# A change to a kernel

A Trainium2 kernel in raw Bass. Each change is traced through the code before it is run; then its result is given, and at the end why.

## The inputs

The reference program's inputs, by name, type and shape:

~~~text
L0_attn_x: float32 [4, 1024, 256]
L0_attn_Wq: float32 [256, 256]
L0_attn_bq: float32 [256]
L0_attn_Wk: float32 [256, 256]
L0_attn_bk: float32 [256]
L0_attn_Wv: float32 [256, 256]
L0_attn_bv: float32 [256]
L0_attn_Wo: float32 [256, 256]
L0_attn_bo: float32 [256]
L0_ffn_wf: float32 [256, 256]
L0_ffn_uf: float32 [256, 256]
L0_ffn_bf: float32 [256]
L0_ffn_wi: float32 [256, 256]
L0_ffn_ui: float32 [256, 256]
L0_ffn_bi: float32 [256]
L0_ffn_wc: float32 [256, 256]
L0_ffn_uc: float32 [256, 256]
L0_ffn_bc: float32 [256]
L0_ffn_wo: float32 [256, 256]
L0_ffn_uo: float32 [256, 256]
L0_ffn_bo: float32 [256]
L0_ffn_in_c: float32 [256]
L0_c: float32 [4, 256]
L0_wmod: float32 [256, 1536]
~~~

## The kernel

This version passes the check below. Parts that the changes do not touch are left out, as marked.

~~~python
from contextlib import ExitStack
import concourse.bass as bass
from concourse import mybir
F32 = mybir.dt.float32
BF16 = mybir.dt.bfloat16
F32R = mybir.dt.float32r
ALU = mybir.AluOpType
ACT = mybir.ActivationFunctionType
AX = mybir.AxisListType
P = 128
BATCH, L, D = 4, 1024, 256
HEADS = 16
DK = D // HEADS
DT = D // P
TT = L // P
HALF = L // 2
GROUPS = HEADS // 2
KT = L // P
STEPS = GROUPS * KT
LEAD = 13
BANKS = 3
RING = 4
STACK = 3 * DK
ROWS = STACK + 3
TILE = 64
VW = DK + 1
# ... lines 27 to 29 left out
GATES = 3
GATE_RING = 4
WQ, WK, WV, WO, WF, WI, WC, WX, UF, UI, UC = range(11)
BQ, BK, BF, BI, BC, C0 = range(6)
BV, BO, BH = range(3)
SA, CA, SB, CB = range(4)
MOD_COLS = (0, 1, 3, 4)
GA, GB = 2, 5
PRODUCTS = ((0, 0), (0, 1), (1, 0))
PIECES = 2
BLOCKS = [(n, h, qk, product[qk]) for n, product in enumerate(PRODUCTS) for h in range(2) for qk in range(2)]
T_ORDER = ((0, 0), (1, 0), (0, 1), (1, 1))
S_ORDER = ((0, 0), (1, 0), (1, 1), (0, 1))
NORM2_STATS = range(20, 24)
# ... lines 44 to 49 stand in the diff
    return [2 * k, 2 * k + 1]
V_CHUNKS = ((0, 4), (5, 5), (6, 6), (7, 7))
# ... lines 52 to 54 left out
BY_ACT = ("maxT", "oT", "hT", "h2T", "qk", "gate", "mod_rows")
class Phase:
# ... lines 57 to 59 left out
    def __init__(self, b, base, split_base, qkv, post, plan=None):
        self.b, self.base, self.split_base, self.qkv, self.post = b, base, split_base, qkv, post
        self.by_turns = plan is not None
        self.plan = self.of_steps() if plan is None else plan
# ... lines 64 to 72 left out
        self.features = [(name, k) for _, name, k in self.plan if name in FEATURES]
        self.at = {step: (name, k) for step, name, k in self.plan}
    def of_steps(self):
        free = [i for i in range(STEPS) if i % KT not in (2, 4)]
        dense = [(n, k) for n, ks in self.POST + self.QKV + self.FFN for k in ks]
        of_next = [n for n, _ in self.QKV]
        plan = []
# ... lines 80 to 85 stand in the diff
            if self.qkv or hp < GROUPS - 1:
                plan.append((hp * KT + 4, "maxT", hp))
        return sorted(plan)
    def place(self, n):
        if self.b >= 0 or n < BESIDE_SCORES:
            return n % (1 + 2 * BANKS)
        return (2 * BANKS, 0, BANKS + 1, BANKS + 2)[(n - BESIDE_SCORES) % (1 + BANKS)]
# ... lines 93 to 97 left out
    def read(self, name, k):
        who = name in BY_ACT
        return self.base[who] + self.order[name, k][who] + 1
# ... lines 101 to 103 left out
        return self.base[0] + self.size[0], self.base[1] + self.size[1]
def planned(*parts):
# ... lines 106 to 112 stand in the diff
               ("gate", range(9, 12)), ("pre", [2, 3]), ("fin", [2, 3]))
def phases():
    before = Phase(-1, (0, 0), 0, True, False, PROLOGUE)
    first = Phase(0, before.end(), 4, True, False)
    start, one = first.end(), Phase(1, (0, 0), 0, True, True)
# ... lines 118 to 123 left out
    after = Phase(BATCH, last.end(), last.split_base + len(last.features), False, True, TAIL)
    return before, first, mid, last, after
def freed(m, n):
    before = 4 * STEPS - 1
# ... lines 128 to 133 left out
def adaln_layer(nc, x, w_all, cols_in, rows_in, cT, wmod_in, pieces, x1_spill, pre_spill, out):
    ctx = ExitStack()
    with ctx:
        def sb(name, shape, dt=F32):
            return ctx.enter_context(nc.sbuf_tensor(name, shape, dt))[:]
        def pb(name, shape, dt=F32):
            return ctx.enter_context(nc.psum_tensor(name, shape, dt))[:]
        def sem(name):
            return ctx.enter_context(nc.semaphore(name))
# ... lines 143 to 146 left out
        w_hi = sb("w_hi", [P, 11, DT, D], F32R)
        w_lo = sb("w_lo", [P, 11, DT, D], F32R)
        uo = sb("uo", [P, DT, D])
        cols = sb("cols", [P, 6, DT])
        rows = sb("rows", [P, 3, D])
        xn = sb("xn", [P, TT, D])
        x1 = sb("x1", [P, TT, D])
        o_tok = sb("o_tok", [P, TT, D])
        f_hi = sb("f_hi", [P, DT, L], F32R)
        f_lo = sb("f_lo", [P, DT, L], F32R)
        cell = sb("cell", [P, DT, L])
        cell_hi = sb("cell_hi", [P, DT, HALF], F32R)
        cell_lo = sb("cell_lo", [P, DT, HALF], F32R)
        cell_sum = sb("cell_sum", [P, DT, HALF])
        gates = sb("gates", [P, GATE_RING, HALF])
# ... lines 162 to 164 left out
        pre = attn
        o_raw = sb("o_raw", [P, HALF])
        inv_sum = sb("inv_sum", [P, 4, 4])
        max_half = sb("max_half", [P, 2, 2 * TT * 2])
        neg_max = sb("neg_max", [P, 2, TT])
        max_rest = sb("max_rest", [P, 2, TT])
        max_parts = sb("max_parts", [P, 2, 3, TT], BF16)
        max_rows = sb("max_rows", [6 * TT, P], F32R)
        cs = sb("cs", [P, DT, BATCH])
# ... lines 174 to 179 stand in the diff
        mean_var = sb("mean_var", [P, 2, TT, 2])
        var_eps = sb("var_eps", [P, 2, TT])
        rstd = sb("rstd", [P, 2, TT])
        minus_half = sb("minus_half", [P, TT])
        ident = sb("ident", [P, P])
        ident_bf = sb("ident_bf", [P, P], BF16)
        wmod = probs.rearrange("p a h l -> p (a h l)")[:, 0:DT * 6 * D].rearrange("p (t n) -> p t n", t=DT)
        silu_wide = probs.rearrange("p a h l -> p (a h l)")[:, DT * 6 * D:].rearrange(
# ... lines 188 to 191 left out
        stack_raw = stack.bitcast(F32)
# ... lines 193 to 205 left out
        qkv_in = sem("qkv_in")
        rest_in = sem("rest_in")
# ... lines 208 to 214 stand in the diff
        ones = sem("ones")
        silu_seq = sem("silu_seq")
        biases_ready = sem("biases_ready")
# ... lines 218 to 223 stand in the diff
        gate_rows = sem("gate_rows")
        mod_ready = sem("mod_ready")
# ... lines 226 to 236 left out
        dve_read = sem("dve_read")
        sums_inverted = sem("sums_inverted")
        stack_in = [sem(f"stack_in{s}") for s in range(RING)]
# ... lines 240 to 245 left out
        ln_done = [sem(f"ln_done{n}") for n in range(2)]
        w_split = sem("w_split")
        rounded = sem("rounded")
        split_features = sem("split_features")
        cell_rounded = sem("cell_rounded")
        cell_split = sem("cell_split")
# ... lines 252 to 254 left out
        res_biased = sem("res_biased")
# ... lines 256 to 262 left out
        cell_ready = sem("cell_ready")
        pre_in = sem("pre_in")
        x1_in = [sem(f"x1_in{n}") for n in range(2)]
        last_tanh = sem("last_tanh")
# ... lines 267 to 274 stand in the diff
            return stack[TILE * h:TILE * (h + 1), slot, 0, :]
        def k_of(slot, h):
            return stack[TILE * h:TILE * (h + 1), slot, 1, :]
        def head_rows(h, r, n, slot, qk):
            return stack_raw[TILE * h + r:TILE * h + r + n, slot, qk, :]
# ... lines 280 to 292 left out
        def _(pe):
            mm = nc.tensor.matmul
# ... lines 295 to 329 left out
            def project_features(dst, et, operands):
                for hi, lo, u in operands:
                    for dt in range(DT):
                        w1, w2 = w_hi[:, u, dt, et * P:(et + 1) * P], w_lo[:, u, dt, et * P:(et + 1) * P]
                        begin, end = (u, dt) == (operands[0][2], 0), (u, dt) == (operands[-1][2], DT - 1)
                        mm(dst, w1, hi[:, dt, :], start=begin, stop=False)
                        mm(dst, w1, lo[:, dt, :], start=False, stop=False)
                        one = mm(dst, w2, hi[:, dt, :], start=False, stop=end)
                return one
# ... lines 339 to 353 left out
            def wait_read(ph, name, k):
                pe.wait_ge(act_read if name in BY_ACT else dve_read, ph.read(name, k))
            def fill(ph, name, k):
# ... lines 357 to 360 left out
                elif (name, k) in ph.beside[:1]:
                    pe.wait_ge(scores_used, 4 * STEPS * BATCH)
                elif not ph.by_turns and n >= back:
                    wait_read(ph, *ph.plan[n - back][1:])
                elif n == 0:
                    wait_past(pe, act_read, ph.base[1])
                    wait_past(pe, dve_read, ph.base[0])
                dst = bank(ph, name, k)
                if name == "norm":
                    pe.wait_ge(acc_used, GROUPS * ph.b + k)
                    for c in range(4):
# ... lines 372 to 378 stand in the diff
                    if ph.by_turns:
                        wait_read(ph, "norm", 0)
                    one = transpose_tokens(dst, o_tok, k)
                elif name == "hT":
                    pe.wait_ge(ln_done[0], 2 * (ph.b + 1) + k // 2 + 1)
                    one = transpose_tokens(dst, xn, k)
                elif name == "h2T":
                    pe.wait_ge(ln_done[1], 2 * (ph.b - 1) + k // 2 + 1)
                    one = transpose_tokens(dst, xn, k)
                elif name == "qk":
                    th = k % 2
                    pe.wait_ge(split_features, ph.split("hT", 2 * th + 1))
                    half = slice(th * HALF, (th + 1) * HALF)
                    one = project_features(dst, k // 4, [(f_hi[:, :, half], f_lo[:, :, half], WQ + k // 2 % 2)])
                elif name == "v":
                    pe.wait_ge(split_features, ph.split("hT", 2 * (k // 2) + 1))
                    one = project_tokens(dst, WV, k)
                elif name == "wo":
                    pe.wait_ge(split_features, ph.split("oT", 2 * (k // 2) + 1))
                    one = project_tokens(dst, WO, k)
# ... lines 399 to 408 stand in the diff
                elif name == "fin":
                    pe.wait_ge(cell_ready, 2 * BATCH + k // 2 + 1)
                    for c in range(2):
                        for dt in range(DT):
                            one = mm(by_token(dst)[:, c, :], cell[:, dt, (2 * k + c) * P:(2 * k + c + 1) * P],
                                     uo[:, dt, :], start=(dt == 0), stop=(dt == DT - 1))
                elif name == "modT":
                    for m in (2 * k, 2 * k + 1):
                        for dt in range(DT):
                            for kt in range(DT):
                                c0 = MOD_COLS[m] * D + dt * P
                                o = (m * DT + dt) * BATCH
                                one = mm(dst[:, o:o + BATCH], wmod[:, kt, c0:c0 + P], silu[:, kt, :],
                                         start=(kt == 0), stop=(kt == DT - 1))
                elif name == "mod_rows":
                    for c in range(2):
                        for kt in range(DT):
                            col = (GA, GB)[k // 2] * D
                            one = mm(by_token(dst)[:, c, :], silu_wide[:, kt, 2 * (k % 2) + c, :],
# ... lines 428 to 446 left out
            pe.wait_ge(silu_ready, 1)
            pe.wait_ge(mod_in, 16)
            for _, name, k in before.plan[:BESIDE_SCORES]:
                if (name, k) == ("qk", 0):
# ... lines 451 to 476 stand in the diff
            pe.wait_ge(scores_used, 32 * GROUPS * BATCH)
            for _, name, k in after.plan:
                fill(after, name, k)
        @block.scalar
        def _(act):
            run = nc.scalar.activation
            def exponentials(ph, i):
                step = STEPS * ph.b + i
                wait_past(act, pv_done, step - 1)
                for n, (h, qh) in enumerate(T_ORDER):
                    m = 4 * i + n
                    act.wait_ge(scoresT_full, 4 * STEPS * ph.b + m + 1)
                    run(probs[:, i % 2, h, qh * HALF:(qh + 1) * HALF], scoresT[m % BANKS],
                        ACT.Exp).then_inc(exp_done, 1)
            def evacuate_output(ph, k):
                act.wait_ge(pv_done, STEPS * ph.b + KT * k)
                nc.scalar.copy(o_raw[:, :], acc[:, :]).then_inc(acc_used, 1)
            def evacuate(ph, name, k):
# ... lines 495 to 497 left out
                src = bank(ph, name, k)
                th, dt = divmod(k, 2)
                half = slice(th * HALF, (th + 1) * HALF)
                if name == "maxT":
                    wait_past(act, max_loaded, 32 * (GROUPS * ph.b + k + 1))
                    nc.scalar.copy(max_rows[:, :], src.bitcast(BF16)[0:6 * TT, 0:P]).then_inc(act_read, 1)
                elif name in FEATURES:
# ... lines 505 to 508 left out
                        wait_past(act, split_done, qk_before(ph, name))
                    if name == "oT":
# ... lines 511 to 517 stand in the diff
                    n, which, et = k, k // 2 % 2, k // 4
                    if n >= 2:
# ... lines 520 to 522 left out
                    run(whole[:, n % 2, :], src, ACT.Identity,
                        bias=cols[:, BQ + which, et:et + 1],
                        scale=1.0 if which else SCALE).then_inc(act_read, 1)
                elif name == "mod_rows":
                    b0 = 2 * (k % 2)
                    nc.scalar.copy(mod_rows[:, k // 2, b0:b0 + 2, :], by_token(src)).then_inc(act_read, 1)
                elif name == "gate":
                    et, gate = k // 3 % 2, k % 3
                    if k == 0:
# ... lines 532 to 538 stand in the diff
                    exponentials(ph, i)
                    if i % KT == 0 and (prior or i):
# ... lines 541 to 544 left out
            run(cs_tanh[:, :, :], cs[:, :, :], ACT.Tanh, scale=0.5).then_inc(cs_tanhed, 1)
            act.wait_ge(qkv_in, 16)
            lo, hi, src = raw[0]
            nc.scalar.copy(w_hi[:, lo:hi, :, :].rearrange("p u t d -> p (u t d)"), src).then_inc(w_rounded, 1)
            act.wait_ge(mod_seq, 1)
            act.wait_ge(biases_ready, 1)
            for _, name, k in before.plan:
                evacuate(before, name, k)
                if (name, k) == ("qk", 3):
# ... lines 554 to 556 left out
                    for block, h, qk, part in BLOCKS:
                        if qk == 0:
# ... lines 559 to 565 stand in the diff
            for _, name, k in after.plan:
                evacuate(after, name, k)
                if name == "fin":
                    act.wait_ge(dve_read, after.read("fin", k))
                    r = result[k]
                    run(r[:, :, :, :], r[:, :, :, :], ACT.Tanh).then_inc(last_tanh, 1)
        @block.vector
        def _(dve):
            v = nc.vector
            def maximum(ph, i, n):
# ... lines 576 to 578 left out
                dve.wait_ge(scores_full, 4 * (STEPS * ph.b + LEAD) + m + 1)
                col = (TT * h + kt) * 2 + kh
                v.tensor_reduce(max_half[:, hp % 2, col:col + 1], scores[m % BANKS][:, :], AX.X,
                                ALU.max).then_inc(scores_used, 1)
            def split_maxima(ph, hp, stage):
# ... lines 584 to 588 left out
                elif stage == 1:
# ... lines 590 to 593 left out
                    v.tensor_tensor(max_rest[:, :, :], neg_max[:, :, :], max_parts[:, :, 0, :],
                                    ALU.subtract).then_inc(max_seq, 1)
                else:
# ... lines 597 to 599 left out
                    v.tensor_tensor(max_parts[:, :, 2, :], max_rest[:, :, :], max_parts[:, :, 1, :],
                                    ALU.subtract).then_inc(max_split, 1)
            def norm_stats(which, src, tiles):
                for n in tiles:
                    one = v.bn_stats(stats[:, which, n, :], src[:, n, :])
                if tiles[-1] % 4 == 3:
# ... lines 606 to 612 stand in the diff
                dve.wait_ge(mean_ready[which], 2 * n + th + 1)
                v.tensor_scalar(var_eps[:, which, 4 * th:4 * th + 4], mean_var[:, which, 4 * th:4 * th + 4, 1], EPS,
                                None, ALU.add).then_inc(var_ready[which], 1)
            def norm_apply(which, n, src, tiles):
                dve.wait_ge(rstd_ready[which], 2 * n + tiles[0] // 4 + 1)
                for t in tiles:
                    one = v.tensor_scalar(xn[:, t, :], src[:, t, :], mean_var[:, which, t, 0:1],
                                          rstd[:, which, t:t + 1], ALU.subtract, ALU.mult)
                if tiles[-1] % 4 == 3:
                    one.then_inc(ln_done[which], 1)
            def split(ph, k):
                dve.wait_ge(act_read, ph.read("qk", k))
                wait_past(dve, parts_out[k % 2], 16 * (k // 2))
                src, hi, lo = whole[:, k % 2, :], parts[:, k % 2, 0, :], parts[:, k % 2, 1, :]
                v.tensor_copy(hi, src).then_inc(split_seq, 1)
                dve.wait_ge(split_seq, k + 1)
                v.tensor_tensor(lo, src, hi.bitcast(F32), ALU.subtract).then_inc(split_done, 1)
            def split_half_tile(ph, name, k):
                th, dt = divmod(k, 2)
                half = slice(th * HALF, (th + 1) * HALF)
# ... lines 633 to 639 left out
            def keep_cell(ph, n):
                th, et = divmod(n, 2)
                f, _, _ = gate_operands(n)
                dve.wait_ge(act_read, ph.read("gate", 3 * n))
                dve.wait_ge(cell_ready, 2 * ph.b + th)
                v.scalar_tensor_tensor(f, f, 1.0, cell[:, et, th * HALF:(th + 1) * HALF], ALU.add,
                                       ALU.mult).then_inc(gate_seq, 1)
            def sum_gates(ph, n):
                th, et = divmod(n, 2)
                f, i, g = gate_operands(n)
                m = 4 * (ph.b - 1) + n
                dve.wait_ge(act_read, ph.read("gate", 3 * n + 2))
                dve.wait_ge(cell_ready, 2 * ph.b + th)
                v.scalar_tensor_tensor(i, i, 1.0, g, ALU.add, ALU.mult).then_inc(gate_seq, 1)
# ... lines 654 to 663 stand in the diff
                    v.reciprocal(inv_sum[:, :, :], o[:, :, :, DK]).then_inc(sums_inverted, 1)
                    dve.wait_ge(sums_inverted, GROUPS * ph.b + k)
                    for h in range(2):
                        head = 2 * hp + h
                        one = v.tensor_tensor(
# ... lines 669 to 672 left out
                    one.then_inc(dve_read, 1)
                elif name == "v":
                    wait_past(dve, v_in[-1], 16 * (ph.b + 1))
                    bias = rows[:, BV, :].rearrange("p (h d) -> p h d", d=DK).unsqueeze(1).to_broadcast(
                        [P, 2, HEADS, DK])
                    one = v.tensor_tensor(v_heads(v_next, 2 * k, 2)[:, :, :, 0:DK],
# ... lines 679 to 768 left out
            v.scalar_tensor_tensor(silu[:, :, :], cs_tanh[:, :, :], 1.0, cs[:, :, :], ALU.add,
                                   ALU.mult).then_inc(silu_seq, 1)
            dve.wait_ge(silu_seq, 1)
            v.tensor_scalar(silu[:, :, :], silu[:, :, :], 0.5, None, ALU.mult).then_inc(silu_ready, 1)
# ... lines 773 to 778 left out
            dve.wait_ge(columns_in, 16)
            v.tensor_scalar(cols[:, BQ, :], cols[:, BQ, :], SCALE, None, ALU.mult)
# ... lines 781 to 786 stand in the diff
                high, low = (u[:, u1:u2, :, :].rearrange("p u t d -> p (u t d)") for u in (w_hi, w_lo))
                dve.wait_ge(w_rounded, 1)
                v.tensor_tensor(low, part, high.bitcast(F32), ALU.subtract).then_inc(w_split, 1)
            def evacuate_modulation(k):
                dve.wait_ge(full, before.full("modT", k))
                v.tensor_copy(modT[:, 2 * k:2 * k + 2, :, :].rearrange("p m t b -> p (m t b)"),
                              bank(before, "modT", k)[:, 2 * k * DT * BATCH:(2 * k + 2) * DT * BATCH]).then_inc(dve_read, 1)
                dve.wait_ge(dve_read, before.read("modT", k))
                v.tensor_scalar(modT[:, 2 * k + 1, :, :], modT[:, 2 * k + 1, :, :], 1.0, None, ALU.add).then_inc(mod_seq, 1)
# ... lines 796 to 801 stand in the diff
                if (name, k) == ("hT", 3):
                    lower_half_of_weights(WV, WO)
                if (name, k) == ("v", 0):
                    dve.wait_ge(bias_in, 48)
                if name == "v":
# ... lines 807 to 815 stand in the diff
                    split_maxima(before, GROUPS - 1, 0)
                if (hp, kt) == (GROUPS + 1, 1):
                    split_maxima(before, GROUPS - 1, 2)
                for n in range(4):
# ... lines 820 to 830 stand in the diff
                if name == "fin":
                    add_last(k)
                elif name in FEATURES:
# ... lines 834 to 854 left out
        def _(pool):
            g = nc.gpsimd
            def split(ph, k):
# ... lines 858 to 864 stand in the diff
                g.tensor_tensor(lo, src, hi.bitcast(F32), ALU.subtract).then_inc(split_done, 1)
            def split_half_tile(ph, name, k):
# ... lines 867 to 925 stand in the diff
                g.tensor_tensor(rstd[:, which, four], var_eps[:, which, four], minus_half[:, four],
                                ALU.pow).then_inc(rstd_ready[which], 1)
# ... lines 928 to 935 stand in the diff
                two = x1[:, 2 * k:2 * k + 2, :]
                g.tensor_tensor(two, attn[:, k % 2, :, :], two, ALU.add).then_inc(x1_ready, 1)
            def add_residual_last(k):
# ... lines 939 to 941 left out
                g.tensor_tensor(r[:, 2:z, :, :], r[:, 2:z, :, :], x1_chunk[:, k % 2, 2:z], ALU.add)
                g.tensor_tensor(r[:, z, :, :], r[:, z, :, :], x1[:, 2 * k:2 * k + 2, :], ALU.add).then_inc(
# ... lines 944 to 950 stand in the diff
                for i in range(STEPS):
                    name, k = ph.at.get(i, (None, 0))
                    if ph.post and i == 1:
                        bias_residual(ph)
                    if not ph.post and i == PREPARE_POST:
                        pool.wait_ge(rest_in, 48)
                        pool.wait_ge(w_split, 2)
# ... lines 958 to 979 left out
                            pattern=[[-1, P]], channel_multiplier=1)
# ... lines 981 to 1000 stand in the diff
            for _, name, k in after.plan:
                if name == "wo":
                    add_residual(after, k)
                if name == "wo" and k % 2:
                    inverse_deviation(1, BATCH - 1, k // 2)
                if (name, k) == ("gate", 5):
# ... lines 1007 to 1013 left out
        def _(sp):
            def load_stack(ph, hp):
                nb, h3 = (ph.b, hp + 3) if hp + 3 < GROUPS else (ph.b + 1, hp + 3 - GROUPS)
                slot = (hp + 3) % RING
# ... lines 1018 to 1026 stand in the diff
                        continue
                    r = block * DK
                    sp.dma_start(head_rows(h, r, DK, slot, qk), part_of[qk, part, h3, h]).then_inc(stack_in[slot], 16)
            def move_values(c, batch, groups_done):
                lo, hi = V_CHUNKS[c]
                wait_past(sp, pv_done, KT * groups_done)
                a, z = 2 * lo * VW, 2 * (hi + 1) * VW
                sp.dma_start(v_now[:, :, a:z], v_next[:, :, a:z]).then_inc(v_in[c], 16)
            def place_maxima(ph, hp):
                slot = (hp + 1) % RING
                sp.wait_ge(act_read, ph.read("maxT", hp))
                for h in range(2):
                    row, half = TILE * h + STACK, 3 * TT
                    sp.dma_start(stack_raw[row:row + 3, slot, 0, :].rearrange("a (q t) -> a q t", t=P),
                                 max_rows.bitcast(F32)[half * h:half * (h + 1), :]
                                 ).then_inc(max_loaded, 16)
# ... lines 1043 to 1064 stand in the diff
                for t in range(BATCH):
                    if t % 2 == 0:
                        sp.wait_ge(result_ready[t // 2], k + 1)
# ... lines 1068 to 1077 stand in the diff
                    if kt == 5 and (ph.qkv or hp < GROUPS - 1):
# ... lines 1079 to 1085 stand in the diff
                        load_residual(ph)
                    if kt == 0 and (ph.qkv or hp + 3 < GROUPS):
# ... lines 1088 to 1111 left out
            for n in range(3):
                sp.dma_start(rows[:, n, :], rows_in[n].partition_broadcast(P)).then_inc(bias_in, 16)
# ... lines 1114 to 1123 left out
            sp.wait_ge(dve_read, before.read("v", 3))
            for c in range(3):
                move_values(c, 0, 0)
            for k in range(4, 8):
                store_parts(before, k)
# ... lines 1129 to 1136 stand in the diff
            sp.wait_ge(scoresT_full, 4 * STEPS * BATCH)
            for t in range(BATCH - 1):
# ... lines 1139 to 1142 left out
            sp.wait_ge(pv_done, STEPS * BATCH)
# ... lines 1144 to 1152 left out
def kernel(**inputs):
# ... lines 1154 to 1171 left out
    args = [nc.dram_tensor(f"in_{n}", v.shape, mybir.dt.from_np(v.dtype), kind="ExternalInput").ap() for n, v in arrays.items()]
    args += [nc.dram_tensor("pieces", (BATCH, 2, 3, D, L), BF16, kind="Internal").ap(),
             nc.dram_tensor("x1_spill", (P, BATCH, TT, D), F32, kind="Internal").ap(),
             nc.dram_tensor("pre_spill", (P, BATCH, TT, D), F32, kind="Internal").ap()]
    args.append(nc.dram_tensor("y", (BATCH, L, D), F32, kind="ExternalOutput").ap())
# ... lines 1177 to 1179 left out
~~~

## The check

Each version is built for the chip and then run in the instruction-level simulator with its race detector on. The run must end, and the outputs must be finite and agree with the reference within bounds. A version can fail by a data race, a semaphore race, a deadlock, NaN or inf, wrong values, a read of memory that it has not written, or a refusal by the build. The simulator fills memory that was never written with NaN and refuses most reads of bytes that still belong to an earlier tile.

## Change 1, to the kernel above

~~~diff
--- before.py
+++ after.py
@@ -44,6 +44,7 @@
 NORM2_MOMENTS = range(24, 26)
 NORM2_APPLY = range(28, 32)
 NORM1_APPLY = range(12, 16)
+FIRST_CELL = 60
 PREPARE_POST = 36
 def pair_of_tiles(i, steps):
     k = steps.index(i)
@@ -80,6 +81,8 @@
         for i, (name, k) in zip(free[2:], dense):
             if self.qkv if name in of_next else self.post:
                 plan.append((i, name, k))
+        if not self.post:
+            plan.append((FIRST_CELL, "from_c0", 0))
         for hp in range(GROUPS):
             if self.post or hp:
                 plan.append((hp * KT + 2, "norm", hp))
@@ -106,7 +109,7 @@
     return [(None, name, k) for name, ks in parts for k in ks]
 PROLOGUE = planned(("modT", [0]), ("hT", range(4)), ("qk", range(4)), ("v", range(4)), ("modT", [1]),
                    ("mod_rows", range(4)), ("qk", range(4, 8)), ("maxT", [GROUPS - 1]))
-BESIDE_SCORES = 13
+BESIDE_SCORES = 18
 FIRST_MAXT = STEPS - LEAD + KT + 2
 TAIL = planned(("norm", [0]), ("oT", range(4)), ("wo", range(4)), ("h2T", [0, 1]), ("gate", range(3)),
                ("h2T", [2, 3]), ("gate", range(3, 6)), ("pre", [0, 1]), ("gate", range(6, 9)), ("fin", [0, 1]),
@@ -174,6 +177,7 @@
         cs_tanh = sb("cs_tanh", [P, DT, BATCH])
         silu = sb("silu", [P, DT, BATCH])
         modT = sb("modT", [P, 4, DT, BATCH])
+        first_bias = sb("first_bias", [P, GATES, DT])
         mod_rows = sb("mod_rows", [P, 2, BATCH, D])
         ga_bo = sb("ga_bo", [P, BATCH, D])
         stats = sb("stats", [P, 2, TT, 6])
@@ -208,7 +212,6 @@
         xn_in = sem("xn_in")
         first_xn_in = [sem(f"first_xn_in{n}") for n in range(2)]
         res_in = sem("res_in")
-        waited = sem("waited")
         zeros = sem("zeros")
         consts = sem("consts")
         filled_once = sem("filled_once")
@@ -218,6 +221,7 @@
         bias_in = sem("bias_in")
         columns_in = sem("columns_in")
         w_rounded = sem("w_rounded")
+        rest_rounded = sem("rest_rounded")
         mod_seq = sem("mod_seq")
         cs_tanhed = sem("cs_tanhed")
         silu_ready = sem("silu_ready")
@@ -267,8 +271,6 @@
         last_gated = sem("last_gated")
         result_ready = [sem(f"result_ready{n}") for n in range(2)]
         out_done = [sem(f"out_done{n}") for n in range(2)]
-        def alone(eng):
-            eng.sem_inc(waited, 1)
         block = ctx.enter_context(nc.Block())
         before, first, mid, last, after = phases()
         def q_of(slot, h):
@@ -372,7 +374,6 @@
                         one = nc.tensor.transpose(dst[:, c * P:(c + 1) * P], o_raw[:, c * P:(c + 1) * P], ident[:, :])
                 elif name == "maxT":
                     pe.wait_ge(max_split, GROUPS * ph.b + k + 2)
-                    alone(pe)
                     one = nc.tensor.transpose(dst.bitcast(BF16)[0:6 * TT, 0:P],
                                               max_parts.rearrange("p h a q -> p (h a q)"), ident_bf[:, :])
                 elif name == "oT":
@@ -399,10 +400,23 @@
                 elif name == "gate":
                     th, et, gate = k // 6, k // 3 % 2, k % 3
                     pe.wait_ge(split_features, ph.split("h2T", 2 * th + 1))
-                    pe.wait_ge(cell_split, 2 * (ph.b - 1) + th + 1)
                     half = slice(th * HALF, (th + 1) * HALF)
-                    one = project_features(dst, et, [(f_hi[:, :, half], f_lo[:, :, half], WF + gate),
-                                                     (cell_hi, cell_lo, UF + gate)])
+                    operands = [(f_hi[:, :, half], f_lo[:, :, half], WF + gate)]
+                    if ph.b > 1:
+                        pe.wait_ge(cell_split, 2 * (ph.b - 2) + th + 1)
+                        operands.append((cell_hi, cell_lo, UF + gate))
+                    one = project_features(dst, et, operands)
+                elif name == "from_c0":
+                    pe.wait_ge(w_split, 4)
+                    pe.wait_ge(columns_in, 16)
+                    for gate in range(GATES):
+                        for et in range(DT):
+                            col = gate * DT + et
+                            for n in range(2 * DT):
+                                w, dt = (w_hi, w_lo)[n // DT], n % DT
+                                one = mm(dst[:, col:col + 1],
+                                         w.bitcast(F32)[:, UF + gate, dt, et * P:(et + 1) * P],
+                                         cols[:, C0, dt:dt + 1], start=(n == 0), stop=(n == 2 * DT - 1))
                 elif name == "pre":
                     pe.wait_ge(split_features, ph.split("h2T", 2 * (k // 2) + 1))
                     one = project_tokens(dst, WX, k)
@@ -451,26 +465,25 @@
                     pe.wait_ge(w_split, 1)
                 if (name, k) == ("v", 0):
                     pe.wait_ge(w_split, 2)
+                if (name, k) == ("mod_rows", 0):
+                    pe.wait_ge(silu_ready, 2)
                 fill(before, name, k)
-            wait_read(before, "qk", 3)
-            wait_read(before, "v", 1)
+            wait_read(before, "mod_rows", 3)
             for i in range(STEPS - LEAD, STEPS):
                 for n in range(4):
                     max_scores(before, i, n)
                 m = BESIDE_SCORES + i - (STEPS - LEAD)
                 if m < len(before.plan) - 1:
                     _, name, k = before.plan[m]
-                    if (name, k) == ("mod_rows", 0):
-                        pe.wait_ge(silu_ready, 2)
                     fill(before, name, k)
                 if i == FIRST_MAXT:
                     pe.wait_ge(act_read, before.end()[1] - 1)
                     pe.wait_ge(dve_read, before.end()[0])
                     fill(before, "maxT", GROUPS - 1)
             steps(first, False)
-            pe.wait_ge(w_split, 6)
+            pe.wait_ge(w_split, 4)
             pe.wait_ge(rest_in, 48)
-            with pe.Fori(1, BATCH - 1) as b:
+            for b in range(1, BATCH - 1):
                 steps(mid(b), True)
             steps(last, True)
             weigh_values(after, 0)
@@ -511,7 +524,6 @@
                         nc.scalar.copy(whole[:, k % 2, :], src).then_inc(act_read, 1)
                     else:
                         t, shift, scale = (ph.b + 1, SA, CA) if name == "hT" else (ph.b - 1, SB, CB)
-                        alone(act)
                         run(whole[:, k % 2, :], src, ACT.Identity, bias=modT[:, shift, dt, bass.ds(t, 1)],
                             scale=modT[:, scale, dt, bass.ds(t, 1)]).then_inc(act_read, 1)
                 elif name == "qk":
@@ -532,7 +544,12 @@
                         act.wait_ge(cell_ready, 2 * ph.b)
                     elif k >= GATE_RING:
                         act.wait_ge(gate_sum, 4 * (ph.b - 1) + (k - GATE_RING) // 3 + 1)
-                    run(gates[:, k % GATE_RING, :], src, ACT.Tanh, bias=cols[:, BF + gate, et:et + 1],
+                    bias = cols[:, BF + gate, et:et + 1]
+                    if ph.b == 1:
+                        if k == 0:
+                            act.wait_ge(dve_read, first.read("from_c0", 0))
+                        bias = first_bias[:, gate, et:et + 1]
+                    run(gates[:, k % GATE_RING, :], src, ACT.Tanh, bias=bias,
                         scale=1.0 if gate == 2 else 0.5).then_inc(act_read, 1)
             def steps(ph, prior):
                 for i in range(STEPS):
@@ -559,7 +576,7 @@
                             act.dma_start(head_rows(h, block * DK, DK, 0, qk),
                                           part_of[qk, part, 0, h]).then_inc(stack_in[0], 16)
             steps(first, False)
-            with act.Fori(1, BATCH - 1) as b:
+            for b in range(1, BATCH - 1):
                 steps(mid(b), True)
             steps(last, True)
             evacuate_output(after, 0)
@@ -606,7 +623,6 @@
                     one.then_inc(stats_ready[which], 1)
             def norm_moments(which, n, th):
                 dve.wait_ge(stats_ready[which], 2 * n + th + 1)
-                alone(dve)
                 for t in range(4 * th, 4 * th + 4):
                     one = v.bn_aggr(mean_var[:, which, t, :], stats[:, which, t, :])
                 one.then_inc(mean_ready[which], 1)
@@ -654,10 +670,15 @@
                 dve.wait_ge(gate_seq, 2 * m + 2)
                 v.tensor_tensor(cell_sum[:, et, :], f, i, ALU.add).then_inc(gate_sum, 1)
             def evacuate(ph, name, k):
-                if name not in ("norm", "v", "wo", "pre"):
+                if name not in ("norm", "v", "wo", "pre", "from_c0"):
                     return
                 dve.wait_ge(full, ph.full(name, k))
                 src = bank(ph, name, k)
+                if name == "from_c0":
+                    for gate in range(GATES):
+                        one = v.scalar_tensor_tensor(first_bias[:, gate, :], src[:, gate * DT:(gate + 1) * DT],
+                                                     1.0 if gate == 2 else 0.5, cols[:, BF + gate, :], ALU.mult, ALU.add)
+                    one.then_inc(dve_read, 1)
                 if name == "norm":
                     hp = (k - 1) % GROUPS
                     o = src.rearrange("p (c j e) -> p c j e", c=4, j=4)
@@ -781,6 +802,9 @@
             v.tensor_scalar(cols[:, BF:BI + 1, :], cols[:, BF:BI + 1, :], 0.5, None, ALU.mult).then_inc(biases_ready, 1)
             for th in range(2):
                 norm_apply(0, 0, xn, range(4 * th, 4 * th + 4))
+            dve.wait_ge(silu_ready, 1)
+            v.tensor_copy(silu_wide[:, :, :, :], silu[:, :, :].unsqueeze(3).to_broadcast(
+                [P, DT, BATCH, P])).then_inc(silu_ready, 1)
             def lower_half_of_weights(u1, u2):
                 lo, hi, src = raw[0]
                 part = src.rearrange("p (u n) -> p u n", u=hi - lo)[:, u1:u2].rearrange("p u n -> p (u n)")
@@ -796,6 +820,7 @@
             for _, name, k in before.plan[:BESIDE_SCORES]:
                 if name == "modT":
                     evacuate_modulation(k)
+                if (name, k) == ("modT", 0):
                     lower_half_of_weights(WQ, WV)
                 if name == "hT":
                     split_half_tile(before, name, k)
@@ -807,9 +832,6 @@
                     evacuate(before, "v", k)
                 if name == "qk":
                     split(before, k)
-            dve.wait_ge(silu_ready, 1)
-            v.tensor_copy(silu_wide[:, :, :, :], silu[:, :, :].unsqueeze(3).to_broadcast(
-                [P, DT, BATCH, P])).then_inc(silu_ready, 1)
             for i in range(STEPS - LEAD, STEPS):
                 hp, kt = divmod(i + LEAD, KT)
                 if (hp, kt) == (GROUPS + 1, 0):
@@ -820,11 +842,9 @@
                     maximum(before, i, n)
                 if (hp, kt) == (GROUPS + 1, 0):
                     split_maxima(before, GROUPS - 1, 1)
-                if i == STEPS - LEAD + 1:
-                    evacuate_modulation(1)
             steps(first)
-            dve.wait_ge(mod_ready, 3)
-            with dve.Fori(1, BATCH - 1) as b:
+            dve.wait_ge(mod_ready, 1)
+            for b in range(1, BATCH - 1):
                 steps(mid(b))
             steps(last)
             for _, name, k in after.plan:
@@ -858,7 +878,6 @@
                 n, m = k, 8 * (ph.b + 1) + k
                 pool.wait_ge(act_read, ph.read("qk", k))
                 wait_past(pool, parts_out[n % 2], 16 * (4 * (ph.b + 1) + n // 2))
-                alone(pool)
                 src, hi, lo = whole[:, n % 2, :], parts[:, n % 2, 0, :], parts[:, n % 2, 1, :]
                 g.tensor_scalar(hi, src, 1.0, 0.0, ALU.mult, ALU.add).then_inc(split_seq, 1)
                 pool.wait_ge(split_seq, m + 1)
@@ -867,59 +886,58 @@
                 th, dt = divmod(k, 2)
                 half = slice(th * HALF, (th + 1) * HALF)
                 pool.wait_ge(act_read, ph.read(name, k))
-                alone(pool)
                 g.tensor_scalar(f_hi[:, dt, half], whole[:, k % 2, :], 1.0, 0.0, ALU.mult, ALU.add).then_inc(rounded, 1)
                 pool.wait_ge(rounded, ph.split(name, k))
                 g.tensor_tensor(f_lo[:, dt, half], whole[:, k % 2, :], f_hi[:, dt, half].bitcast(F32),
                                 ALU.subtract).then_inc(split_features, 1)
             def split_weights(n):
                 lo, hi, src = raw[n]
-                u1, u2 = (u[:, lo:hi, :, :].rearrange("p u t d -> p (u t d)") for u in (w_hi, w_lo))
-                g.tensor_scalar(u1, src, 1.0, 0.0, ALU.mult, ALU.add).then_inc(w_split, 1)
-                pool.wait_ge(w_split, 2 * n + 1)
-                g.tensor_tensor(u2, src, u1.bitcast(F32), ALU.subtract).then_inc(w_split, 1)
+                src = src.rearrange("p (u n) -> p u n", u=hi - lo)
+                for u in range(lo, hi):
+                    u1, u2 = (w[:, u, :, :].rearrange("p t d -> p (t d)") for w in (w_hi, w_lo))
+                    g.tensor_scalar(u1, src[:, u - lo, :], 1.0, 0.0, ALU.mult, ALU.add).then_inc(rest_rounded, 1)
+                    pool.wait_ge(rest_rounded, u - WO + 1)
+                    one = g.tensor_tensor(u2, src[:, u - lo, :], u1.bitcast(F32), ALU.subtract)
+                one.then_inc(w_split, 1)
             def split_cell(t, th):
                 half = slice(th * HALF, (th + 1) * HALF)
                 g.tensor_scalar(cell_hi, cell[:, :, half], 1.0, 0.0, ALU.mult, ALU.add).then_inc(cell_rounded, 1)
-                pool.wait_ge(cell_rounded, 2 * t + th + 1)
+                pool.wait_ge(cell_rounded, 2 * (t - 1) + th + 1)
                 g.tensor_tensor(cell_lo, cell[:, :, half], cell_hi.bitcast(F32), ALU.subtract).then_inc(cell_split, 1)
             def advance_cell(ph, th):
-                if th == 0:
+                if th == 0 and ph.b > 1:
                     pool.wait_ge(full, ph.full("gate", 5))
-                    alone(pool)
                     split_cell(ph.b - 1, 1)
                 halve_cell(ph, th)
                 if th == 1:
                     pool.wait_ge(full, ph.full("gate", 11))
-                    alone(pool)
                     pool.wait_ge(cell_ready, 2 * ph.b + 1)
-                    alone(pool)
                     split_cell(ph.b, 0)
             def start_cell():
-                pool.wait_ge(w_split, 6)
+                pool.wait_ge(w_split, 4)
                 for et in range(DT):
                     g.tensor_scalar(cell[:, et, :], cols[:, C0, et:et + 1].to_broadcast([P, L]), 1.0, 0.0, ALU.mult,
                                     ALU.add).then_inc(cell_ready, 1)
-                pool.wait_ge(cell_ready, 2)
-                split_cell(0, 0)
             def limit_gates():
                 pool.wait_ge(bias_in, 48)
                 pool.wait_ge(act_read, before.read("mod_rows", 3))
                 for n in range(2):
-                    gate, sign, done = mod_rows[:, n], ga_bo, 4 * n
-                    g.tensor_scalar(sign, gate, 0.0, 2.0, ALU.is_ge, ALU.mult).then_inc(gate_rows, 1)
-                    pool.wait_ge(gate_rows, done + 1)
-                    g.tensor_scalar(sign, sign, 1.0, -1.0, ALU.mult, ALU.add).then_inc(gate_rows, 1)
-                    pool.wait_ge(gate_rows, done + 2)
-                    g.tensor_tensor(gate, gate, sign, ALU.mult).then_inc(gate_rows, 1)
-                    pool.wait_ge(gate_rows, done + 3)
-                    g.tensor_scalar(gate, gate, 0.25, 1.0, ALU.max, ALU.mult).then_inc(gate_rows, 1)
-                    pool.wait_ge(gate_rows, done + 4)
-                    g.tensor_tensor(gate, gate, sign, ALU.mult).then_inc(mod_ready, 1)
-                    pool.wait_ge(mod_ready, n + 1)
-                g.tensor_tensor(ga_bo, mod_rows[:, 0, :, :], rows[:, BO:BO + 1, :].to_broadcast([P, BATCH, D]),
-                                ALU.mult).then_inc(mod_ready, 1)
-                pool.wait_ge(mod_ready, 3)
+                    for b in range(BATCH):
+                        gate, sign, done = mod_rows[:, n, b, :], ga_bo[:, b, :], 5 * (BATCH * n + b)
+                        g.tensor_scalar(sign, gate, 0.0, 2.0, ALU.is_ge, ALU.mult).then_inc(gate_rows, 1)
+                        pool.wait_ge(gate_rows, done + 1)
+                        g.tensor_scalar(sign, sign, 1.0, -1.0, ALU.mult, ALU.add).then_inc(gate_rows, 1)
+                        pool.wait_ge(gate_rows, done + 2)
+                        g.tensor_tensor(gate, gate, sign, ALU.mult).then_inc(gate_rows, 1)
+                        pool.wait_ge(gate_rows, done + 3)
+                        g.tensor_scalar(gate, gate, 0.25, 1.0, ALU.max, ALU.mult).then_inc(gate_rows, 1)
+                        pool.wait_ge(gate_rows, done + 4)
+                        g.tensor_tensor(gate, gate, sign, ALU.mult).then_inc(gate_rows, 1)
+                        pool.wait_ge(gate_rows, done + 5)
+                for b in range(BATCH):
+                    one = g.tensor_tensor(ga_bo[:, b, :], mod_rows[:, 0, b, :], rows[:, BO, :], ALU.mult)
+                one.then_inc(mod_ready, 1)
+                pool.wait_ge(mod_ready, 1)
             def inverse_deviation(which, n, th):
                 pool.wait_ge(var_ready[which], 2 * n + th + 1)
                 four = slice(4 * th, 4 * th + 4)
@@ -928,8 +946,10 @@
             def bias_residual(ph):
                 t = ph.b - 1
                 pool.wait_ge(res_in, 16 * ph.b)
-                g.tensor_tensor(x1[:, :, :], x1[:, :, :], ga_bo[:, bass.ds(t, 1), :].to_broadcast([P, TT, D]),
-                                ALU.add).then_inc(res_biased, 1)
+                for k in range(4):
+                    two = x1[:, 2 * k:2 * k + 2, :]
+                    one = g.tensor_tensor(two, two, ga_bo[:, bass.ds(t, 1), :].to_broadcast([P, 2, D]), ALU.add)
+                one.then_inc(res_biased, 1)
             def add_residual(ph, k):
                 pool.wait_ge(dve_read, ph.read("wo", k))
                 pool.wait_ge(res_biased, ph.b)
@@ -944,7 +964,6 @@
                     result_ready[1], 1)
             def halve_cell(ph, th):
                 pool.wait_ge(gate_sum, 4 * (ph.b - 1) + 2 * th + 2)
-                alone(pool)
                 g.tensor_scalar(cell[:, :, th * HALF:(th + 1) * HALF], cell_sum[:, :, :], 0.5, 0.0, ALU.mult,
                                 ALU.add).then_inc(cell_ready, 1)
             def steps(ph):
@@ -981,20 +1000,22 @@
             g.affine_select(out=ident_bf[:, :], in_=ident_bf[:, :], compare_op=ALU.not_equal, fill=1.0, base=0,
                             pattern=[[-1, P]], channel_multiplier=1).then_inc(consts, 1)
             pool.wait_ge(consts, 1)
-            def ones_of_keys(n, s0, s1):
-                for h in range(2):
-                    one = g.memset(stack_raw[TILE * h + TILE // 2:TILE * (h + 1), s0:s1, 1, :], 1.0)
+            def ones_of_keys(n, slots):
+                for slot in slots:
+                    for h in range(2):
+                        one = g.memset(stack_raw[TILE * h + TILE // 2:TILE * (h + 1), slot, 1, :], 1.0)
                 one.then_inc(ones, 1)
                 pool.wait_ge(ones, n)
-            ones_of_keys(1, 0, 1)
+            ones_of_keys(1, [0])
             for th in range(2):
                 inverse_deviation(0, 0, th)
+            pool.wait_ge(ln_done[0], 2)
+            ones_of_keys(2, range(1, RING))
             pool.wait_ge(split_done, 4)
-            ones_of_keys(2, 1, RING)
             for k in range(4, 8):
                 split(before, k)
             steps(first)
-            with pool.Fori(1, BATCH - 1) as b:
+            for b in range(1, BATCH - 1):
                 steps(mid(b))
             steps(last)
             bias_residual(after)
@@ -1018,9 +1039,7 @@
                 if h3 in (0, GROUPS // 2):
                     for n in range(2):
                         sp.wait_ge(parts_out[n], 64 * nb + (32 if h3 == 0 else 64))
-                        alone(sp)
                 wait_past(sp, scoresT_full, 4 * KT * (GROUPS * ph.b + hp))
-                alone(sp)
                 part_of = halves[bass.ds(nb, 1)].rearrange("o k c (g h d) t -> (o k) c g h d t", g=GROUPS, h=2)
                 for block, h, qk, part in BLOCKS:
                     if (ph.by_turns, h3, qk) == (True, 0, 0):
@@ -1043,22 +1062,18 @@
             def store_parts(ph, k):
                 et, which, th = k // 4, k // 2 % 2, k % 2
                 sp.wait_ge(split_done, 8 * (ph.b + 1) + k + 1)
-                alone(sp)
                 dst = halves[bass.ds(ph.b + 1, 1), which, :, et * P:(et + 1) * P, th * HALF:(th + 1) * HALF]
                 sp.dma_start(dst.rearrange("o c p t -> p (o c) t"), parts.bitcast(F32)[:, k % 2, :, :]).then_inc(parts_out[k % 2], 16)
             def load_residual(ph):
                 sp.wait_ge(act_read, ph.base[1])
-                alone(sp)
                 sp.dma_start(x1[:, :, :], tokens(x[bass.ds(ph.b - 1, 1)].rearrange("o n d -> (o n) d"))).then_inc(res_in, 16)
             def store_pre(ph, k):
                 t = ph.b - 1
                 sp.wait_ge(dve_read, ph.read("pre", k))
-                alone(sp)
                 sp.dma_start(pre_spill[:, bass.ds(t, 1), 2 * k:2 * k + 2, :].rearrange("p o n d -> p (o n) d"),
                              pre[:, k % 2, :, :]).then_inc(pre_out[k % 2], 16)
             def store_x1(ph):
                 sp.wait_ge(x1_ready, 4 * ph.b)
-                alone(sp)
                 sp.dma_start(x1_spill[:, bass.ds(ph.b - 1, 1), :, :].rearrange("p o n d -> p (o n) d"),
                              x1[:, :, :]).then_inc(x1_out, 16)
             def store_result(k):
@@ -1068,10 +1083,8 @@
                     sp.dma_start(tokens(out[t])[:, 2 * k:2 * k + 2, :], result[k][:, t]).then_inc(out_done[k % 2], 16)
             def spilled(ph):
                 sp.wait_ge(x1_out, 16 * ph.b)
-                alone(sp)
                 for n in range(2):
                     sp.wait_ge(pre_out[n], 32 * ph.b)
-                    alone(sp)
             def steps(ph):
                 for i in range(STEPS):
                     hp, kt = divmod(i, KT)
@@ -1079,7 +1092,6 @@
                         place_maxima(ph, hp)
                     if i == 0 and ph.qkv:
                         sp.wait_ge(act_read, ph.base[1])
-                        alone(sp)
                         sp.dma_start(xn[:, :, :], tokens(x[bass.ds(ph.b + 1, 1)].rearrange("o n d -> (o n) d"))
                                      ).then_inc(xn_in, 16)
                     if i == 0 and ph.post:
@@ -1129,8 +1141,8 @@
             load_stack(before, 7)
             place_maxima(before, GROUPS - 1)
             steps(first)
-            sp.wait_ge(w_split, 6)
-            with sp.Fori(1, BATCH - 1) as b:
+            sp.wait_ge(w_split, 4)
+            for b in range(1, BATCH - 1):
                 steps(mid(b))
             steps(last)
             load_residual(after)
~~~

### Trace

1. Hunks in order.
 - `FIRST_CELL = 60`; `of_steps` appends `(60, "from_c0", 0)` when `not self.post`.
 - `BESIDE_SCORES` goes from 13 to 18.
 - New SBUF `first_bias` [128, 3, 2] fp32 and new semaphore `rest_rounded`; `waited` and every `alone` go.
 - PE: `gate` drops the cell operands in batch 1 and waits on `cell_split` with shifted counts; new `from_c0` matmuls; the `silu_ready >= 2` wait moves; `wait_read(before, "mod_rows", 3)`; `w_split` 6 becomes 4; Fori becomes a Python loop.
 - ACT: gate bias from `first_bias` when `ph.b == 1`, after a `dve_read` wait.
 - DVE: `from_c0` evacuation; `silu_wide` is written earlier; `evacuate_modulation(1)` moves; `mod_ready` 3 becomes 1.
 - Pool: `split_weights` per matrix, `split_cell` counts, `start_cell`, `limit_gates` per batch, `bias_residual` in four parts, `ones_of_keys` by slot.
 - SP: the `alone` calls go, `w_split` becomes 4, Python loop.

2. Phase plan. The constants are GROUPS = 16 // 2 = 8, KT = 1024 // 128 = 8, STEPS = 64. `first = Phase(0, before.end(), 4, True, False)` has `qkv` True and `post` False, with `plan=None`, so `of_steps` runs. `if not self.post: plan.append((FIRST_CELL, "from_c0", 0))` adds (60, "from_c0", 0). The loop over `hp` then adds `(hp * KT + 4, "maxT", hp)` whenever `self.qkv or hp < GROUPS - 1`. At hp = 0 this is step 4, at hp = 3 it is 28, at hp = 7 it is 7 * 8 + 4 = 60, and `qkv` is True. Do two entries share step 60? They do: (60, "from_c0", 0) and (60, "maxT", 7). The `free` list excludes `i % KT in (2, 4)`, and 60 % 8 = 4, so 60 is a step reserved for maxT.

3. What the tables do with the pair. `return sorted(plan)` puts "from_c0" before "maxT". `self.at = {step: (name, k) for step, name, k in self.plan}` keeps the last value for a repeated key, so `first.at[60] == ("maxT", 7)`. `from_c0` has no key in `at`, yet stays in `self.plan`. Pool's loop shows the use: `name, k = ph.at.get(i, (None, 0))`. The step loops of PE, ACT and DVE are in left-out lines; the table built for looking up a step is `at`. On that lookup, PE never calls `fill(first, "from_c0", 0)` and DVE never evacuates it.

4. Are the counts made from `plan`, so that they include the lost entry? `read` returns `self.base[who] + self.order[name, k][who] + 1`, and `end` adds `self.size`. The lines filling `order` and `size` are left out, but `first.read("from_c0", 0)` must resolve for ACT, and `fill` indexes by `ph.plan[n - back]`, so positions are plan positions. "from_c0" is not in `BY_ACT`, so it takes one `dve_read` count. The plan holds it just ahead of maxT 7.

5. Consequence at step 60. Let maxT 7 be the N-th increment of `full` by plan count. PE's `fill` of maxT 7 first waits for the read of the plan entry ahead of it, "from_c0", which DVE never makes, so PE stops before that transpose with only N - 2 produced. ACT's maxT evacuation needs its full count; the wait itself is in left-out lines, but the DVE counterpart is `dve.wait_ge(full, ph.full(name, k))`. ACT thus stands at N with `full` at N - 2. Can a later fill supply the missing ones? Dense entries of `first` are QKV only. The largest dense steps belong to FFN, which `first` does not run, and after step 60 there is no norm or maxT. The next fill is in batch 1, at step 2 or so, six steps on. Past its own wait PE could not get there either: value products need `exp_done`, which ACT raises in program order, and scoresT has only BANKS = 3 banks and probs two slots. ACT is in a FIFO queue behind its evacuation, and PE itself stops in step 60.

6. Would a later increment rescue the counts if step 5 were looser? DVE's `dve_read` total would stay one short for the rest of the run. At the tail, `act.wait_ge(dve_read, after.read("fin", k))` for k = 3 asks for every planned DVE read, and one was never issued. That wait cannot be met either. Counts that are too high only delay, so this shortage ends in a stop. `first_bias` would be unwritten at gate 0 of batch 1, but the wait of step 5 is earlier.

7. `BESIDE_SCORES`. PROLOGUE is 1 + 4 + 4 + 4 = 13 entries, modT 1 makes 14, mod_rows makes 18, then qk 4 to 7 gives 22 and maxT 23. The loop fills m = 18..21 at i = 51..54, and maxT at `FIRST_MAXT` = 64 - 13 + 10 = 61. `place` gives 6, 0, 4, 5 for the four qk. PE waits for `mod_rows` 3 on ACT first. The earlier v reads are on DVE; modT 1 follows them in the plan, and `mod_seq` orders its users only in part. The left-out lines of `beside` prevent a full check; no failure is shown here.

8. `split_weights`. `rest_rounded` waits `u - WO + 1` with WO = 3: u = 3 gives 1, u = 6 gives 4, u = 10 gives 8, matching eight matrices if raw[1] begins at WO. `w_split` becomes 1 and 2 from DVE and then 3 and 4 from Pool, so `>= 4` holds for all users.

9. Cell counts. In batch 1, th = 1, `split_cell(1, 0)` waits 2 * 0 + 0 + 1 = 1 on `cell_rounded`. In batch 2, `split_cell(1, 1)` waits 2, then `split_cell(2, 0)` waits 3. PE in batch 2 waits `2 * 0 + th + 1` = 1, then 2. These agree. The gate matmuls of batch 1 never read `cell_hi`, and their group ends on `operands[-1]` = WF + gate with dt 1, so `stop` is set.

10. `limit_gates`. `done` = 5 * (4n + b): b = 0 starts at 0, n = 1, b = 3 starts at 35 and ends at 40. Each multiply is waited for before `ga_bo` is written again. The single `mod_ready` increment matches DVE's wait for 1. The last multiply alone carries it; each Pool core owns its own 16 partitions, and completion of the last covers its core's earlier shares.

11. `from_c0` operands are legal in form: fp32 both sides, output 6 columns in one bank, groups opened one after another, DVE with one PSUM input. They do not matter if the entry is never issued.

12. Weighing. The riskiest item is the shared step 60: the plan counts an entry that the step table drops. It happens on every schedule. The forecast is that ACT waits at maxT 7 of batch 0 for a `full` count PE never reaches, and PE waits ahead of that transpose for the `dve_read` count of the lost entry: a deadlock, before the unwritten `first_bias` could be read.

Verdict before the run: it deadlocks (chance of passing: 6 in 100).

### Result

The version deadlocked.

~~~text
DeadlockException: Deadlock detected!
simulate(): machine quiescent with 29 timeline(s) still parked — deadlock:
  core 0 I-11487: parked on SemWait { wait: SyncWait { sync_type: semaphore, id: 127, ant_name: Some("scores_full"), wait_mode: sem_ge_imm, wait_value: Some(297), wait_reg: None }, receive_overhead_ns: 7 }
  core 0 I-14082: parked on SemWait { wait: SyncWait { sync_type: semaphore, id: 107, ant_name: Some("res_in"), wait_mode: sem_ge_imm, wait_value: Some(16), wait_reg: None }, receive_overhead_ns: 35 }
[cut]
~~~

## Trying a fix

Steps 2 to 5 of the trace found this fault. `scores_full` 297 is `maximum` in batch 0: 4 * 13 + 244 + 1, so step 61, just after the shared step 60. `res_in` 16 is Pool's `bias_residual` in batch 1. The other 27 timelines are cut.

~~~diff
--- before.py
+++ after.py
@@ -45,5 +45,5 @@
 NORM2_APPLY = range(28, 32)
 NORM1_APPLY = range(12, 16)
-FIRST_CELL = 60
+FIRST_CELL = 61
 PREPARE_POST = 36
 def pair_of_tiles(i, steps):
~~~

Since 61 % 8 = 5, the new step collides with no `norm` or `maxT`, and the FFN entries that could take so late a step are absent from `first`. Every planned entry then has its own key in `at`, so `full` and `dve_read` match the plan. The new risk is that `from_c0` now runs for the first time: its fp32 matmuls, and the left-out end of DVE's `evacuate`, where a bare `else` would count it twice. The other counts hold in the trace, so a pass is likely. Chance of passing: 84 in 100.

The patched version passed the check.

The pass confirms that the plan of `first` runs to its end with step 61 and that the outputs agree; it was not run on a chip. The patch cures the fault and gives up nothing printed. That FFN takes the late steps, and that step 61 meets no dense entry of `first`, was taken from left-out lists. The bare `else` was a guess too, and the pass shows no double count. No other printed place needs mending.

## Why change 1 failed

The deciding rule is in `self.at`: a dictionary keeps one entry per step, while the plan keeps both. Before the change, `free` left out `i % KT in (2, 4)`, the residues of norm and maxT, so dense entries could not meet them; `FIRST_CELL` bypassed that filter. A chip would hang too (not run): the Trainium skill's page on debugging hangs names unsatisfiable semaphore waits as a usual cause.

The trace in hindsight. Steps 2 and 3 decided it. Step 3 (that PE, ACT and DVE look up `at`), step 4 (how `order` and `size` are filled) and step 5 (ACT's wait on `full`, and the dense entries of `first`) rest on left-out lines; the message and the one-number repair support them without naming ACT or PE. The pass of the patched version settles, for the simulator, the doubt in step 7 about `beside` and the condition on `raw[1]` in step 8. No second fault was named; the unwritten `first_bias` in steps 6 and 12 follows from the same lost entry.

To carry over. When an entry is added to a step plan that is turned into a dictionary by step, compute every periodic entry's step up to the last group and check that the key is free, since counts taken from the list still include an entry the dictionary drops.
